# A change to a kernel

A Trainium2 kernel in raw Bass. Each change is traced through the code before it is run; then its result is given, and at the end why.

## The reference

~~~python
import numpy as np
import jax
import jax.numpy as jnp
def _softmax(x, axis=-1):
    return jax.nn.softmax(x, axis=axis)
def _gelu(x):
    return jax.nn.gelu(x, approximate=True)
def _silu(x):
    return jax.nn.silu(x)
def _sigmoid(x):
    return jax.nn.sigmoid(x)
def _layernorm(x, axis=-1, eps=1e-05):
    m = jnp.mean(x, axis=axis, keepdims=True)
    v = jnp.var(x, axis=axis, keepdims=True)
    return (x - m) / jnp.sqrt(v + eps)
def _scatter_add(tgt, idx, src, axis=0):
    return tgt.at[idx].add(src)
def _segment_sum(src, seg, n):
    return jax.ops.segment_sum(src, seg, n)
kernel_name = 'mk_rec_standalone_d1_rec_r8_88d6e7'
def setup_inputs(seed: int=0):
    np.random.seed(seed)
    _w = jnp.asarray
    def _rec_inputs():
        import jax
        import jax.numpy as jnp
        _rk = jax.random.key(seed)
        r_visual = 0.000121155 + 1.00018 * jax.random.normal(jax.random.fold_in(_rk, 1), (2048, 256), jnp.float32)
        r_user_id = jax.random.randint(jax.random.fold_in(_rk, 2), (2048,), 79, 999919, jnp.int32)
        r_hour = jax.random.randint(jax.random.fold_in(_rk, 3), (2048,), 0, 24, jnp.int32)
        r_scale = jax.random.uniform(jax.random.fold_in(_rk, 4), (2048, 1), jnp.float32, 0.0, 0.999884)
        r_gender = jax.random.randint(jax.random.fold_in(_rk, 5), (2048,), 0, 2, jnp.int32)
        r_age = jax.random.randint(jax.random.fold_in(_rk, 6), (2048,), 0, 8, jnp.int32)
        r_attribute = jax.random.randint(jax.random.fold_in(_rk, 7), (2048,), 0, 40, jnp.int32)
        return (r_visual, r_user_id, r_hour, r_scale, r_gender, r_age, r_attribute)
    r_visual, r_user_id, r_hour, r_scale, r_gender, r_age, r_attribute = _rec_inputs()
    def _L0_rec_setup():
        import jax, jax.numpy as jnp
        import numpy as np
        NUM_USERS = 125000
        NUM_AGES = 8
        NUM_ATTR = 40
        FACE_K = 64
        VISUAL_DIM = 256
        HIDDEN = 512
        BATCH = 2048
        VOCAB = NUM_USERS + 24 + 2 + NUM_AGES + NUM_ATTR
        key = jax.random.key(seed)
        ks = jax.random.split(key, 24)
        s = 0.02
        inp = {'user_id': jax.random.randint(ks[0], (BATCH,), 0, NUM_USERS), 'hour': jax.random.randint(ks[1], (BATCH,), 0, 24), 'visual': jax.random.normal(ks[2], (BATCH, VISUAL_DIM), jnp.float32), 'scale': jax.random.uniform(ks[3], (BATCH, 1), jnp.float32), 'gender': jax.random.randint(ks[4], (BATCH,), 0, 2), 'age': jax.random.randint(ks[5], (BATCH,), 0, NUM_AGES), 'attribute': jax.random.randint(ks[6], (BATCH,), 0, NUM_ATTR), 'user_emb': jax.random.normal(ks[7], (NUM_USERS, FACE_K), jnp.float32) * s, 'hour_emb': jax.random.normal(ks[8], (24, FACE_K), jnp.float32) * s, 'gender_emb': jax.random.normal(ks[9], (2, FACE_K), jnp.float32) * s, 'age_emb': jax.random.normal(ks[10], (NUM_AGES, FACE_K), jnp.float32) * s, 'attr_emb': jax.random.normal(ks[11], (NUM_ATTR, FACE_K), jnp.float32) * s, 'visu_w': jax.random.normal(ks[12], (FACE_K, VISUAL_DIM), jnp.float32) * s, 'visu_b': jnp.zeros((FACE_K,), jnp.float32), 'fm_w': jax.random.normal(ks[13], (2, VOCAB), jnp.float32) * s, 'fm_b': jnp.zeros((2,), jnp.float32), 'w1': jax.random.normal(ks[14], (HIDDEN, 6 * FACE_K), jnp.float32) * s, 'b1': jnp.zeros((HIDDEN,), jnp.float32), 'w2': jax.random.normal(ks[15], (HIDDEN, HIDDEN), jnp.float32) * s, 'b2': jnp.zeros((HIDDEN,), jnp.float32), 'w3': jax.random.normal(ks[16], (2, HIDDEN), jnp.float32) * s, 'b3': jnp.zeros((2,), jnp.float32)}
        return inp
    _L0_rec_all = _L0_rec_setup()
    _L0_rec_in = {k: v for k, v in _L0_rec_all.items() if k in ('user_emb', 'hour_emb', 'gender_emb', 'age_emb', 'attr_emb', 'visu_w', 'visu_b', 'fm_w', 'fm_b', 'w1', 'b1', 'w2', 'b2', 'w3', 'b3')}
    del _L0_rec_all
    return {'r_visual': r_visual, 'r_user_id': r_user_id, 'r_hour': r_hour, 'r_scale': r_scale, 'r_gender': r_gender, 'r_age': r_age, 'r_attribute': r_attribute, 'L0_rec_user_emb': _L0_rec_in['user_emb'], 'L0_rec_hour_emb': _L0_rec_in['hour_emb'], 'L0_rec_gender_emb': _L0_rec_in['gender_emb'], 'L0_rec_age_emb': _L0_rec_in['age_emb'], 'L0_rec_attr_emb': _L0_rec_in['attr_emb'], 'L0_rec_visu_w': _L0_rec_in['visu_w'], 'L0_rec_visu_b': _L0_rec_in['visu_b'], 'L0_rec_fm_w': _L0_rec_in['fm_w'], 'L0_rec_fm_b': _L0_rec_in['fm_b'], 'L0_rec_w1': _L0_rec_in['w1'], 'L0_rec_b1': _L0_rec_in['b1'], 'L0_rec_w2': _L0_rec_in['w2'], 'L0_rec_b2': _L0_rec_in['b2'], 'L0_rec_w3': _L0_rec_in['w3'], 'L0_rec_b3': _L0_rec_in['b3']}
def reference(r_visual, r_user_id, r_hour, r_scale, r_gender, r_age, r_attribute, L0_rec_user_emb, L0_rec_hour_emb, L0_rec_gender_emb, L0_rec_age_emb, L0_rec_attr_emb, L0_rec_visu_w, L0_rec_visu_b, L0_rec_fm_w, L0_rec_fm_b, L0_rec_w1, L0_rec_b1, L0_rec_w2, L0_rec_b2, L0_rec_w3, L0_rec_b3):
    import jax
    import jax.numpy as jnp
    def _L0_rec_ref(user_id, hour, visual, scale, gender, age, attribute, user_emb, hour_emb, gender_emb, age_emb, attr_emb, visu_w, visu_b, fm_w, fm_b, w1, b1, w2, b2, w3, b3):
        import jax, jax.numpy as jnp
        import numpy as np
        NUM_USERS = 125000
        NUM_AGES = 8
        NUM_ATTR = 40
        FACE_K = 64
        VISUAL_DIM = 256
        HIDDEN = 512
        BATCH = 2048
        VOCAB = NUM_USERS + 24 + 2 + NUM_AGES + NUM_ATTR
        B = user_id.shape[0]
        cols = jnp.stack([user_id, NUM_USERS + hour, NUM_USERS + 24 + gender, NUM_USERS + 24 + 2 + age, NUM_USERS + 24 + 2 + NUM_AGES + attribute], axis=1)
        linear_part = fm_w[:, cols].sum(axis=2).T + fm_b
        user = user_emb[user_id]
        hr = hour_emb[hour]
        face = jnp.stack([gender_emb[gender], attr_emb[attribute], age_emb[age]], axis=1)
        face = scale[:, None, :] * jnp.tanh(face)
        embeddings = jnp.concatenate([user[:, None, :], hr[:, None, :], face], axis=1)
        so = jnp.square(embeddings.sum(axis=1)) - jnp.square(embeddings).sum(axis=1)
        second_order = 0.5 * so.sum(axis=1)
        fm = linear_part + second_order[:, None]
        vis = visual @ visu_w.T + visu_b
        x = jnp.concatenate([embeddings.reshape(B, 5 * FACE_K), vis], axis=1)
        x = jax.nn.relu(x @ w1.T + b1)
        x = jax.nn.relu(x @ w2.T + b2)
        x = x @ w3.T + b3
        return jax.nn.softmax(fm + x, axis=1)
    y = _L0_rec_ref(r_user_id, r_hour, r_visual, r_scale, r_gender, r_age, r_attribute, L0_rec_user_emb, L0_rec_hour_emb, L0_rec_gender_emb, L0_rec_age_emb, L0_rec_attr_emb, L0_rec_visu_w, L0_rec_visu_b, L0_rec_fm_w, L0_rec_fm_b, L0_rec_w1, L0_rec_b1, L0_rec_w2, L0_rec_b2, L0_rec_w3, L0_rec_b3)
    return y
_drawn_inputs = setup_inputs
def setup_inputs(seed=0):
    import zlib
    import numpy as np
    out = dict(_drawn_inputs(seed))
    spreads = {'L0_rec_visu_b': (0.0, 0.8),
     'L0_rec_fm_b': (0.0, 0.662),
     'L0_rec_b1': (0.0, 0.8),
     'L0_rec_b2': (0.0, 2.0),
     'L0_rec_b3': (0.0, 0.697)}
    factors = {'r_visual': 8.0,
     'r_scale': 8.0,
     'L0_rec_user_emb': 24.539,
     'L0_rec_hour_emb': 25.325,
     'L0_rec_gender_emb': 8.0,
     'L0_rec_age_emb': 8.0,
     'L0_rec_attr_emb': 8.0,
     'L0_rec_visu_w': 8.0,
     'L0_rec_w1': 8.0,
     'L0_rec_w2': 8.0,
     'L0_rec_fm_w': 8.0}
    for name, (base, spread) in spreads.items():
        noise = np.random.default_rng([zlib.crc32(name.encode()), seed]).standard_normal(out[name].shape)
        drawn = base * np.exp(spread * noise) if base else spread * noise
        out[name] = jnp.asarray(drawn.astype(out[name].dtype))
    for name, factor in factors.items():
        out[name] = (out[name] * factor).astype(out[name].dtype)
    return out
~~~

## The kernel

This version passes the check below. Parts that the changes do not touch are left out, as marked.

~~~python
import concourse.bass as bass
from concourse import mybir
from contextlib import ExitStack
P = 128
ROWS = 2048
GROUP = 256
TILES_PER_GROUP = GROUP // P
GROUPS = ROWS // GROUP
TILES = ROWS // P
EMB = 64
VIS = 256
HIDDEN = 512
KT = HIDDEN // P
FIELD_SIZES = (24, 2, 8, 40)
LOOKUP = sum(FIELD_SIZES)
BIAS_ROWS = 2
ROWS_A = LOOKUP + BIAS_ROWS
ROWS_B = LOOKUP - FIELD_SIZES[0]
# ... lines 19 to 28 stand in the diff
    ALU = mybir.AluOpType
    ACT = mybir.ActivationFunctionType
    AX = mybir.AxisListType.X
    ctx = ExitStack()
    with ctx:
        def sb(name, shape, dt=fp32):
            return ctx.enter_context(nc.sbuf_tensor(name, shape, dt))
        def pb(name, shape, dt=fp32):
            return ctx.enter_context(nc.psum_tensor(name, shape, dt))
        def sem(name):
            return ctx.enter_context(nc.semaphore(name))
# ... lines 40 to 74 stand in the diff
        fm_idx = sb("fm_idx", [P, TILES], i32)
        user_rows = sb("user_rows", [P, TILES, EMB])
        fm_rows = sb("fm_rows", [P, TILES, 2])
        user_pad = sb("user_pad", [P, 2, TILES_PER_GROUP, P])
# ... lines 79 to 93 left out
        sum_sq = sb("sum_sq", [P, TILES])
        user_norm = sb("user_norm", [P, TILES])
        scale2 = sb("scale2", [P, TILES])
# ... lines 97 to 102 stand in the diff
        top = sb("top", [P, TILES])
        shifted = sb("shifted", [P, TILES, 2])
        expd = sb("expd", [P, TILES, 2])
        denom = sb("denom", [P, TILES])
        inv = sb("inv", [P, TILES])
        probs = sb("probs", [P, TILES, 2])
# ... lines 109 to 111 left out
        ps_l2 = [pb(f"ps_l2_{j}", [P, HIDDEN]) for j in range(4)]
        ids_in = sem("ids_in")
        first_in = sem("first_in")
        second_in = sem("second_in")
        rest_in = sem("rest_in")
# ... lines 117 to 131 stand in the diff
        out_done = sem("out_done")
        dve_step = sem("dve_step")
        act_step = sem("act_step")
        pool_step = sem("pool_step")
        pad_zeroed = sem("pad_zeroed")
# ... lines 137 to 139 left out
        fold_done = sem("fold_done")
        fold_hi_done = sem("fold_hi_done")
        fold_lo_done = sem("fold_lo_done")
        w1_hi_done = sem("w1_hi_done")
        w1_lo_done = sem("w1_lo_done")
        w2_hi_done = sem("w2_hi_done")
# ... lines 146 to 154 stand in the diff
        hots_ready = sem("hots_ready")
        xa_ready = sem("xa_ready")
        xa_hi_done = sem("xa_hi_done")
# ... lines 158 to 161 left out
        fm_ready = sem("fm_ready")
        fm_face_done = sem("fm_face_done")
        fm_taken = sem("fm_taken")
        l2_ready = sem("l2_ready")
        l2_free = sem("l2_free")
        user_norm_done = sem("user_norm_done")
        sum_sq_done = sem("sum_sq_done")
        logits_shifted = sem("logits_shifted")
# ... lines 170 to 181 stand in the diff
            return bass.ds(g * TILES_PER_GROUP, TILES_PER_GROUP)
# ... lines 183 to 204 stand in the diff
        @block.gpsimd
        def _(pool):
            nc.gpsimd.memset(user_pad[:], 0.0).then_inc(pad_zeroed, 1)
            pool.wait_ge(emb_idx_ready, 1)
            for t in range(TILES):
                g = t // TILES_PER_GROUP
                if t % TILES_PER_GROUP == 0 and g >= 2:
                    pool.wait_ge(user_in[g % 2], 16 * TILES_PER_GROUP * (g // 2))
# ... lines 213 to 217 left out
            for t in range(TILES):
                nc.gpsimd.indirect_dma_start(
                    out=fm_rows[:, t, :], out_offset=None, in_=fm_user,
                    in_offset=bass.IndirectOffsetOnAxis(ap=fm_idx[:, t:t + 1], axis=0),
                ).then_inc(fm_rows_in, 16)
            for p in range(2):
# ... lines 224 to 233 stand in the diff
                nc.gpsimd.tensor_tensor(out=fm_sq[:, part, :], in0=fm_total[:, part, :],
# ... lines 235 to 250 stand in the diff
                              consts[0:ROWS_X, 2:3]).then_inc(scale_parts, 1)
            def pad_copy(g, parity):
                act.wait_ge(user_in[parity], pad_level(g, parity))
                nc.scalar.activation(user_pad[:, parity, :, EMB:P], user_rows[:, tiles(g), :],
# ... lines 255 to 273 stand in the diff
            for k in range(KT):
# ... lines 275 to 315 stand in the diff
        def _(dve):
            linked = [0]
            def link(ins):
# ... lines 319 to 324 stand in the diff
            link(last)
            for n in range(2):
                last = nc.vector.tensor_tensor(id_wrap[:, n, :], id_neg[:, n, :], ids[:], ALU.add)
            link(last)
            nc.vector.tensor_scalar(emb_idx[:], id_wrap[:, 0, :], 0.0, float(USERS - 1), ALU.max,
# ... lines 330 to 337 stand in the diff
                                               scalar=consts[0:ROWS_X, 1:2], in1=sc_raw[:, parity, :],
                                               op0=ALU.mult, op1=ALU.add).then_inc(scale_merged, 1)
                nc.vector.tensor_scalar(r(hot[:, parity, :]), codes[0:ROWS_A, cols(g)],
                                        consts[0:ROWS_A, 0:1], None, ALU.is_equal)
                dve.wait_ge(scale_merged, g + 1)
                nc.vector.scalar_tensor_tensor(out=r(hot_scaled[:, parity, :]), in0=codes[:, cols(g)],
                                               scalar=consts[0:ROWS_X, 0:1], in1=sc_part[:, parity, :],
                                               op0=ALU.is_equal, op1=ALU.mult).then_inc(hots_ready, 1)
            def inputs_lo(g, parity):
                dve.wait_ge(xa_hi_done, g + 1)
                nc.vector.scalar_tensor_tensor(out=r(xa_lo[:, parity, :]), in0=ps_xa[:, 0:GROUP],
                                               scalar=visb[:, 0:1], in1=xa_hi[:, parity, :],
                                               op0=ALU.add, op1=ALU.subtract).then_inc(xa_lo_done, 1)
            def hidden_lo(g, parity):
                for j in range(2):
                    dve.wait_ge(h_hi_done, g * 2 + j + 1)
                    nc.vector.scalar_tensor_tensor(out=r(h_lo[:, parity, 2 * j:2 * j + 2, :]), in0=ps_h[j][:],
                                                   scalar=0.0, in1=h_hi[:, parity, 2 * j:2 * j + 2, :],
                                                   op0=ALU.max, op1=ALU.subtract).then_inc(h_lo_done, 1)
            def fm_take(g, parity):
                dve.wait_ge(fm_ready, g + 1)
                ps = ps_fm[:, 0:TILES_PER_GROUP * FM_COLS].rearrange("p (t c) -> p t c", c=FM_COLS)
                nc.vector.tensor_copy(fm_small[:, tiles(g), :], ps[:, :, 2 * EMB:FM_COLS])
                for t in range(TILES_PER_GROUP):
                    last = nc.vector.tensor_scalar(face_scaled[:, parity, t, :], ps[:, t, EMB:2 * EMB],
                                                   scale_c[:, bass.ds(g * TILES_PER_GROUP + t, 1)], None, ALU.mult)
                last.then_inc(fm_face_done, 1)
                dve.wait_ge(fm_face_done, g + 1)
# ... lines 366 to 425 stand in the diff
            nc.vector.tensor_tensor(norms[:, 0, :], user_norm[:], fm_small[:, :, 2], ALU.add)
            link(nc.vector.tensor_tensor(norms[:, 1, :], scale2[:], fm_small[:, :, 3], ALU.mult))
            link(nc.vector.tensor_tensor(norms[:, 2, :], norms[:, 0, :], norms[:, 1, :], ALU.add))
            link(nc.vector.tensor_tensor(norms[:, 3, :], sum_sq[:], norms[:, 2, :], ALU.subtract))
            for j in range(2):
# ... lines 431 to 449 stand in the diff
                pe.wait_ge(pad_ready, g + 1)
                for t in range(TILES_PER_GROUP):
                    nc.tensor.transpose(ps_xa[:, t * P:(t + 1) * P], user_pad[:, parity, t, :], ident[:])
                for k in range(2):
                    last = nc.tensor.matmul(ps_xa[0:EMB, 0:GROUP], visw[:, k, :], vis_in[:, k, cols(g)],
                                            start=(k == 0), stop=(k == 1))
                last.then_inc(xa_ready, 1)
            def layer1(g, parity):
                pe.wait_ge(hots_ready, g + 1)
                pe.wait_ge(xa_lo_done, g + 1)
                for m in range(KT):
# ... lines 461 to 465 left out
                    nc.tensor.matmul(o, r(w1_hi[:, mc]), r(xa_hi[:, parity, :]), start=False, stop=False)
                    nc.tensor.matmul(o, r(w1_lo[:, mc]), r(xa_hi[:, parity, :]), start=False, stop=False)
                    last = nc.tensor.matmul(o, r(w1_hi[:, mc]), r(xa_lo[:, parity, :]), start=False, stop=True)
# ... lines 469 to 474 stand in the diff
                    nc.tensor.matmul(o, h, r(tab_hi[:]), start=True, stop=False)
                    last = nc.tensor.matmul(o, h, r(tab_lo[:]), start=False, stop=True)
                last.then_inc(fm_ready, 1)
            def layer2(g, parity, t):
# ... lines 479 to 525 stand in the diff
           L0_rec_w3, L0_rec_b3):
    import numpy as np
# ... lines 528 to 530 left out
    visual = np.asarray(r_visual).T.reshape(2, P, ROWS).transpose(1, 0, 2)
    by_tile = lambda a: np.asarray(a).reshape(TILES, P).T
    ids = [np.asarray(a)[None, :] for a in (r_hour, r_gender, r_age, r_attribute)]
    repeated = [np.repeat(a, n, axis=0) for a, n in zip(ids, FIELD_SIZES)]
    code_rows = np.concatenate(repeated + [np.zeros((BIAS_ROWS, ROWS), ids[0].dtype)] + repeated[1:])
# ... lines 536 to 592 stand in the diff
    aps = [nc.dram_tensor(name, a.shape, mybir.dt.from_np(a.dtype), kind="ExternalInput").ap()
           for name, a in arrays.items()]
    out = nc.dram_tensor("out", (P, TILES, 2), mybir.dt.float32, kind="ExternalOutput").ap()
# ... lines 596 to 598 left out
~~~

## The check

Each version is built for the chip and then run in the instruction-level simulator with its race detector on. The run must end, and the outputs must be finite and agree with the reference within bounds. A version can fail by a data race, a semaphore race, a deadlock, NaN or inf, wrong values, a read of memory that it has not written, or a refusal by the build. The simulator fills memory that was never written with NaN and refuses most reads of bytes that still belong to an earlier tile. The race detector takes semaphore waits and drains, with what follows from them, as order. Queue order serves between TensorE's matmuls and transposes, except in the row-tile case below; on another engine it does not order a compute instruction's write after an earlier compute instruction's read, whatever the distance. It also counts as data races, when nothing orders them, two engines on one PSUM bank and 32-partition quadrant, reads included; two matmuls from different row tiles of one tiling mode into one bank and quadrant; and two Pool instructions in which different Q7 cores both read or both write the same 16 partitions, the cores being counted from each operand's start partition. A wait on an engine's compute instruction covers its earlier compute instructions. Most reads of SBUF or PSUM bytes last written under another tensor's name are refused, padding included.

## Change 1, to the kernel above

~~~diff
--- before.py
+++ after.py
@@ -19,10 +19,15 @@
 ROWS_X = ROWS_A + ROWS_B
 USERS = 125000
 VOCAB = USERS + LOOKUP
+WARM_UP = 14
 FM_COLS = 2 * EMB + 4
-def rec_program(nc, visual, user_ids, code_rows, scale_rows, scale_cols, user_emb, fm_user,
-                hidden1_w, fold_w, fold_tables, bias_onehot, b1_row, lookup_rows, linear_rows,
-                visu_w, visu_b, w2, b2_rows, w3, row_consts, identity, out):
+FOLD_COLS = 2 * ROWS_X
+CONST_COLS = 5
+VISW_COLS = 2 * EMB
+SMALL_EARLY = FOLD_COLS + CONST_COLS
+SMALL_LATE = VISW_COLS + 1 + P
+def rec_program(nc, visual, user_ids, lookup_inputs, scale_cols, user_emb, fm_user, hidden1_w, fold_w,
+                small_early, small_late, b1_rows, lookup_tables, w2, out_rows, out):
     fp32 = mybir.dt.float32
     fp32r = mybir.dt.float32r
     i32 = mybir.dt.int32
@@ -40,35 +45,40 @@
         def r(ap):
             return ap.bitcast(fp32r)
         ids = sb("ids", [P, TILES], i32)
-        codes = sb("codes", [ROWS_X, ROWS], i32)
-        scale_b = sb("scale_b", [ROWS_X, ROWS])
+        lookup_in = sb("lookup_in", [ROWS_X, 2, ROWS], i32)
+        codes = lookup_in[:, 0, :]
+        scale_b = lookup_in[:, 1, :].bitcast(fp32)
         scale_c = sb("scale_c", [P, TILES])
         vis_in = sb("vis_in", [P, 2, ROWS])
-        consts = sb("consts", [P, 5])
-        ident = sb("ident", [P, P])
+        early = sb("early", [P, SMALL_EARLY])
+        late = sb("late", [P, SMALL_LATE])
+        fold_t = early[:, 0:FOLD_COLS].rearrange("p (n r) -> p n r", n=2)
+        consts = early[:, FOLD_COLS:SMALL_EARLY]
+        visw = late[:, 0:VISW_COLS].rearrange("p (k d) -> p k d", k=2)
+        visb = late[:, VISW_COLS:VISW_COLS + 1]
+        ident = late[:, VISW_COLS + 1:SMALL_LATE]
+        b1_raw = sb("b1_raw", [2, HIDDEN + ROWS_X])
         w1_raw = sb("w1_raw", [P, HIDDEN])
         fold_w_sb = sb("fold_w_sb", [P, 2, HIDDEN])
-        fold_t = sb("fold_t", [P, 2, ROWS_X])
-        bias_hot = sb("bias_hot", [1, ROWS_X])
-        b1_sb = sb("b1_sb", [1, HIDDEN])
         tab = sb("tab", [ROWS_A, FM_COLS])
-        visw = sb("visw", [P, 2, EMB])
-        visb = sb("visb", [P, 1])
         w2_raw = sb("w2_raw", [P, KT, HIDDEN])
-        b2_raw = sb("b2_raw", [2, HIDDEN])
-        w3_b = sb("w3_b", [P, 2, HIDDEN])
+        out_b = sb("out_b", [P, 3, HIDDEN])
+        b2_b = out_b[:, 0, :]
+        w3_b = out_b[:, 1:3, :]
+        warm = sb("warm", [P, HIDDEN], mybir.dt.bfloat16)
         w1_hi = sb("w1_hi", [P, HIDDEN])
         w1_lo = sb("w1_lo", [P, HIDDEN])
         w2_hi = sb("w2_hi", [P, KT, HIDDEN])
         w2_lo = sb("w2_lo", [P, KT, HIDDEN])
         fold_hi = sb("fold_hi", [ROWS_X, HIDDEN])
         fold_lo = sb("fold_lo", [ROWS_X, HIDDEN])
+        norm_sink = sb("norm_sink", [ROWS_A, 2, EMB])
         tab_hi = sb("tab_hi", [ROWS_A, FM_COLS])
         tab_lo = sb("tab_lo", [ROWS_A, FM_COLS])
-        b2_hi = sb("b2_hi", [2, HIDDEN])
-        b2_tmp = sb("b2_tmp", [2, HIDDEN])
-        b2_split = sb("b2_split", [2, HIDDEN])
-        ones2 = sb("ones2", [2, P])
+        b1_hi = sb("b1_hi", [2, HIDDEN])
+        b1_part = sb("b1_part", [2, HIDDEN])
+        b1_split = sb("b1_split", [2, HIDDEN])
+        b1_onehot = sb("b1_onehot", [2, ROWS_X])
         id_neg = sb("id_neg", [P, 2, TILES])
         id_wrap = sb("id_wrap", [P, 2, TILES])
         emb_idx = sb("emb_idx", [P, TILES], i32)
@@ -97,6 +107,7 @@
         norms = sb("norms", [P, 4, TILES])
         base_lin = sb("base_lin", [P, TILES, 2])
         base = sb("base", [P, TILES, 2])
+        hidden2 = sb("hidden2", [P, 4, HIDDEN])
         dot_sink = sb("dot_sink", [P, 4, 2, HIDDEN])
         mlp = sb("mlp", [P, TILES, 2])
         logits = sb("logits", [P, TILES, 2])
@@ -117,15 +128,14 @@
         vis_first_in = sem("vis_first_in")
         vis_second_in = sem("vis_second_in")
         vis_rest_in = sem("vis_rest_in")
-        consts_in = sem("consts_in")
-        ident_in = sem("ident_in")
-        visw_in = sem("visw_in")
+        early_in = sem("early_in")
+        late_in = sem("late_in")
         w1_in = sem("w1_in")
         fold_in = sem("fold_in")
         tab_in = sem("tab_in")
         w2_in = [sem(f"w2_in{k}") for k in range(2)]
-        w3_in = sem("w3_in")
-        b2_in = sem("b2_in")
+        out_rows_in = sem("out_rows_in")
+        b1_in = sem("b1_in")
         scale_c_in = sem("scale_c_in")
         user_in = [sem(f"user_in{p}") for p in range(2)]
         fm_rows_in = sem("fm_rows_in")
@@ -146,9 +156,10 @@
         w2_lo_done = sem("w2_lo_done")
         tab_hi_done = sem("tab_hi_done")
         tab_lo_done = sem("tab_lo_done")
-        b2_parts_done = sem("b2_parts_done")
-        b2_done = sem("b2_done")
-        ones_done = sem("ones_done")
+        b1_parts_done = sem("b1_parts_done")
+        b1_done = sem("b1_done")
+        warm_zeroed = sem("warm_zeroed")
+        dots_done = sem("dots_done")
         pad_ready = sem("pad_ready")
         scale_parts = sem("scale_parts")
         scale_merged = sem("scale_merged")
@@ -170,12 +181,6 @@
         exp_done = sem("exp_done")
         probs_done = sem("probs_done")
         LOOP_STEPS = GROUPS - 2
-        def in_loop(eng, step):
-            with eng.Fori(0, LOOP_STEPS // 2) as i:
-                for parity in range(2):
-                    step(i * 2 + parity, parity, True, True)
-            step(GROUPS - 2, 0, True, False)
-            step(GROUPS - 1, 1, False, False)
         def cols(g):
             return bass.ds(g * GROUP, GROUP)
         def tiles(g):
@@ -183,22 +188,24 @@
         block = ctx.enter_context(nc.Block())
         @block.sync
         def _(sp):
-            def rows(lo, hi, arrived):
-                sp.dma_start(codes[:, lo:hi], code_rows[:, lo:hi]).then_inc(arrived, 16)
-                sp.dma_start(scale_b[:, lo:hi], scale_rows[:, lo:hi]).then_inc(arrived, 16)
+            def rows(lo, hi, arrived, vis_arrived):
+                sp.dma_start(lookup_in[:, :, lo:hi], lookup_inputs[:, :, lo:hi]).then_inc(arrived, 16)
+                sp.dma_start(vis_in[:, :, lo:hi], visual[:, :, lo:hi]).then_inc(vis_arrived, 16)
             sp.dma_start(ids[:], user_ids).then_inc(ids_in, 16)
-            sp.dma_start(consts[:], row_consts).then_inc(consts_in, 16)
-            rows(0, GROUP, first_in)
-            sp.dma_start(ident[:], identity).then_inc(ident_in, 16)
-            sp.dma_start(vis_in[:, :, 0:GROUP], visual[:, :, 0:GROUP]).then_inc(vis_first_in, 16)
+            sp.dma_start(early[:], small_early).then_inc(early_in, 16)
+            sp.dma_start(fold_w_sb[:], fold_w).then_inc(fold_in, 16)
+            sp.dma_start(b1_raw[:], b1_rows).then_inc(b1_in, 16)
+            sp.dma_start(late[:], small_late).then_inc(late_in, 16)
+            rows(0, GROUP, first_in, vis_first_in)
+            sp.dma_start(w1_raw[:], hidden1_w).then_inc(w1_in, 16)
             for k in range(2):
                 sp.dma_start(w2_raw[:, 2 * k:2 * k + 2, :], w2[:, 2 * k:2 * k + 2, :]).then_inc(w2_in[k], 16)
-            rows(GROUP, 2 * GROUP, second_in)
-            sp.dma_start(vis_in[:, :, GROUP:2 * GROUP], visual[:, :, GROUP:2 * GROUP]).then_inc(vis_second_in, 16)
-            sp.dma_start(w3_b[:], w3.rearrange("(a j) n -> a j n", a=1).to_broadcast([P, 2, HIDDEN])).then_inc(w3_in, 16)
+            rows(GROUP, 2 * GROUP, second_in, vis_second_in)
+            sp.dma_start(tab[:, 0:2 * EMB + 2], lookup_tables).then_inc(tab_in, 16)
             sp.dma_start(scale_c[:], scale_cols).then_inc(scale_c_in, 16)
-            rows(2 * GROUP, ROWS, rest_in)
-            sp.dma_start(vis_in[:, :, 2 * GROUP:ROWS], visual[:, :, 2 * GROUP:ROWS]).then_inc(vis_rest_in, 16)
+            sp.dma_start(out_b[:], out_rows.rearrange("(a j) n -> a j n", a=1)
+                         .to_broadcast([P, 3, HIDDEN])).then_inc(out_rows_in, 16)
+            rows(2 * GROUP, ROWS, rest_in, vis_rest_in)
             sp.wait_ge(probs_done, 1)
             sp.dma_start(out, probs[:]).then_inc(out_done, 16)
             sp.wait_ge(out_done, 16)
@@ -224,10 +231,11 @@
                 pool.wait_ge(user_in[p], 16 * TILES // 2)
             nc.gpsimd.tensor_tensor(out=user_sq[:], in0=user_rows[:], in1=user_rows[:],
                                     op=ALU.mult).then_inc(user_norm_done, 1)
-            half = TILES // 2
-            for n in range(2):
-                part = slice(n * half, (n + 1) * half)
-                pool.wait_ge(fm_taken, (n + 1) * GROUPS // 2)
+            done = 0
+            for n, groups in enumerate((GROUPS - 2, GROUPS)):
+                part = slice(done * TILES_PER_GROUP, groups * TILES_PER_GROUP)
+                done = groups
+                pool.wait_ge(fm_taken, groups + 1)
                 nc.gpsimd.tensor_tensor(out=fm_total[:, part, :], in0=fm_sum[:, part, :],
                                         in1=user_rows[:, part, :], op=ALU.add).then_inc(pool_step, 1)
                 pool.wait_ge(pool_step, n + 1)
@@ -235,16 +243,6 @@
                                         in1=fm_total[:, part, :], op=ALU.mult).then_inc(sum_sq_done, 1)
         @block.scalar
         def _(act):
-            act.dma_start(fold_t[:], fold_tables).then_inc(fold_in, 16)
-            act.dma_start(fold_w_sb[:], fold_w).then_inc(fold_in, 16)
-            act.dma_start(bias_hot[:], bias_onehot).then_inc(fold_in, 16)
-            act.dma_start(b1_sb[:], b1_row).then_inc(fold_in, 16)
-            act.dma_start(visw[:], visu_w).then_inc(visw_in, 16)
-            act.dma_start(visb[:], visu_b).then_inc(visw_in, 16)
-            act.dma_start(w1_raw[:], hidden1_w).then_inc(w1_in, 16)
-            act.dma_start(tab[:, 0:2 * EMB], lookup_rows).then_inc(tab_in, 16)
-            act.dma_start(tab[:, 2 * EMB:2 * EMB + 2], linear_rows).then_inc(tab_in, 16)
-            act.dma_start(b2_raw[:], b2_rows).then_inc(b2_in, 16)
             def scale_split(g, parity):
                 nc.scalar.activation(r(sc_hi[:, parity, :]), scale_b[:, cols(g)], ACT.Copy)
                 nc.scalar.mul(sc_raw[:, parity, :], scale_b[:, cols(g)],
@@ -255,19 +253,22 @@
                                      ACT.Copy).then_inc(pad_ready, 1)
             def pad_level(g, parity):
                 return (g - parity) * (16 * TILES_PER_GROUP // 2) + 16 * TILES_PER_GROUP
-            act.wait_ge(fold_in, 64)
+            act.wait_ge(early_in, 16)
             nc.scalar.activation(fold_t[EMB:P, 0, :], fold_t[EMB:P, 0, :], ACT.Tanh)
             nc.scalar.activation(fold_t[:, 1, :], fold_t[:, 1, :], ACT.Tanh).then_inc(tables_tanh, 1)
+            act.wait_ge(b1_in, 16)
+            nc.scalar.activation(r(b1_onehot[:]), b1_raw[:, HIDDEN:HIDDEN + ROWS_X], ACT.Copy)
+            nc.scalar.activation(r(b1_hi[:]), b1_raw[:, 0:HIDDEN], ACT.Copy)
+            nc.scalar.mul(b1_part[:], b1_raw[:, 0:HIDDEN], consts[0:2, 3:4]).then_inc(b1_parts_done, 1)
+            act.wait_ge(first_in, 16)
+            scale_split(0, 0)
+            act.wait_ge(pad_zeroed, 1)
+            pad_copy(0, 0)
+            act.wait_ge(fold_done, 1)
+            nc.scalar.activation(r(fold_hi[:]), ps_l2[0][0:ROWS_X, :], ACT.Copy).then_inc(fold_hi_done, 1)
             act.wait_ge(w1_in, 16)
             nc.scalar.activation(r(w1_hi[:]), w1_raw[:], ACT.Copy).then_inc(w1_hi_done, 1)
-            act.wait_ge(consts_in, 16)
-            act.wait_ge(first_in, 32)
-            scale_split(0, 0)
-            act.wait_ge(fold_done, 1)
-            nc.scalar.activation(r(fold_hi[:]), ps_l2[0][0:ROWS_X, :], ACT.Copy).then_inc(fold_hi_done, 1)
-            act.wait_ge(pad_zeroed, 1)
-            pad_copy(0, 0)
-            act.wait_ge(visw_in, 32)
+            act.wait_ge(late_in, 16)
             act.wait_ge(xa_ready, 1)
             nc.scalar.activation(r(xa_hi[:, 0, :]), ps_xa[:, 0:GROUP], ACT.Identity,
                                  bias=visb[:, 0:1]).then_inc(xa_hi_done, 1)
@@ -275,41 +276,39 @@
                 if k % 2 == 0:
                     act.wait_ge(w2_in[k // 2], 16)
                 nc.scalar.activation(r(w2_hi[:, k, :]), w2_raw[:, k, :], ACT.Copy).then_inc(w2_hi_done, 1)
-            act.wait_ge(b2_in, 16)
-            nc.scalar.activation(r(b2_hi[:]), b2_raw[:], ACT.Copy)
-            nc.scalar.mul(b2_tmp[:], b2_raw[:], consts[0:2, 4:5]).then_inc(b2_parts_done, 1)
-            act.wait_ge(tab_in, 32)
-            nc.scalar.activation(tab[:, EMB:2 * EMB], tab[:, EMB:2 * EMB], ACT.Tanh).then_inc(act_step, 1)
-            act.wait_ge(act_step, 1)
-            nc.scalar.activation(dot_sink[0:ROWS_A, 3, 0, 0:EMB], tab[:, 0:EMB], ACT.Square,
-                                 accum_out=tab[:, 2 * EMB + 2:2 * EMB + 3])
-            nc.scalar.activation(dot_sink[0:ROWS_A, 3, 1, 0:EMB], tab[:, EMB:2 * EMB], ACT.Square,
-                                 accum_out=tab[:, 2 * EMB + 3:2 * EMB + 4]).then_inc(act_step, 1)
-            act.wait_ge(act_step, 2)
-            nc.scalar.activation(r(tab_hi[:]), tab[:], ACT.Copy).then_inc(tab_hi_done, 1)
-            act.wait_ge(second_in, 32)
-            scale_split(1, 1)
-            pad_copy(1, 1)
             def hidden_hi(g, parity):
                 for j in range(2):
                     act.wait_ge(h_ready, g * 2 + j + 1)
                     nc.scalar.activation(r(h_hi[:, parity, 2 * j:2 * j + 2, :]), ps_h[j][:],
                                          ACT.Relu).then_inc(h_hi_done, 1)
             hidden_hi(0, 0)
-            def step(g, parity, front, codes_ahead):
-                if not front:
-                    return
+            pad_copy(1, 1)
+            act.wait_ge(second_in, 16)
+            scale_split(1, 1)
+            act.wait_ge(tab_in, 16)
+            nc.scalar.activation(tab[:, EMB:2 * EMB], tab[:, EMB:2 * EMB], ACT.Tanh).then_inc(act_step, 1)
+            act.wait_ge(act_step, 1)
+            nc.scalar.activation(norm_sink[:, 0, :], tab[:, 0:EMB], ACT.Square,
+                                 accum_out=tab[:, 2 * EMB + 2:2 * EMB + 3])
+            nc.scalar.activation(norm_sink[:, 1, :], tab[:, EMB:2 * EMB], ACT.Square,
+                                 accum_out=tab[:, 2 * EMB + 3:2 * EMB + 4]).then_inc(act_step, 1)
+            act.wait_ge(act_step, 2)
+            nc.scalar.activation(r(tab_hi[:]), tab[:], ACT.Copy).then_inc(tab_hi_done, 1)
+            def step(g, parity, codes_ahead):
                 nxt = 1 - parity
                 act.wait_ge(xa_ready, g + 2)
                 nc.scalar.activation(r(xa_hi[:, nxt, :]), ps_xa[:, 0:GROUP], ACT.Identity,
                                      bias=visb[:, 0:1]).then_inc(xa_hi_done, 1)
                 if codes_ahead:
                     pad_copy(g + 2, parity)
-                    act.wait_ge(rest_in, 32)
+                    act.wait_ge(rest_in, 16)
                     act.wait_ge(scale_merged, g + 1)
                     scale_split(g + 2, parity)
                 hidden_hi(g + 1, nxt)
-            in_loop(act, step)
+            with act.Fori(0, LOOP_STEPS // 2) as i:
+                for parity in range(2):
+                    step(i * 2 + parity, parity, True)
+            step(GROUPS - 2, 0, False)
             act.wait_ge(logits_shifted, 1)
             nc.scalar.activation(expd[:], shifted[:], ACT.Exp).then_inc(exp_done, 1)
         @block.vector
@@ -319,6 +318,7 @@
                 linked[0] += 1
                 ins.then_inc(dve_step, 1)
                 dve.wait_ge(dve_step, linked[0])
+            nc.vector.memset(warm[:], 0.0).then_inc(warm_zeroed, 1)
             dve.wait_ge(ids_in, 16)
             for n, size in enumerate((USERS, VOCAB)):
                 last = nc.vector.tensor_scalar(id_neg[:, n, :], ids[:], 0.0, float(size), ALU.is_lt, ALU.mult)
@@ -330,8 +330,9 @@
                                     ALU.min).then_inc(emb_idx_ready, 1)
             nc.vector.tensor_scalar(fm_idx[:], id_wrap[:, 1, :], 0.0, float(VOCAB - 1), ALU.max,
                                     ALU.min).then_inc(fm_idx_ready, 1)
-            nc.vector.memset(ones2[:], 1.0).then_inc(ones_done, 1)
             nc.vector.memset(inv[:], 0.0).then_inc(l2_free, 4)
+            nc.vector.memset(denom[:], 0.0).then_inc(dots_done, 4)
+            nc.vector.memset(top[:], 0.0).then_inc(fm_taken, 1)
             def make_hots(g, parity):
                 dve.wait_ge(scale_parts, g + 1)
                 nc.vector.scalar_tensor_tensor(out=sc_part[:, parity, :], in0=sc_hi[:, parity, :],
@@ -366,60 +367,62 @@
                 nc.vector.tensor_tensor(out=fm_sum[:, tiles(g), :], in0=ps[:, :, 0:EMB],
                                         in1=face_scaled[:, parity, :, :], op=ALU.add).then_inc(fm_taken, 1)
             def output_dots(g, parity, t):
+                slot = 2 * parity + t
                 dve.wait_ge(l2_ready, g * 2 + t + 1)
-                dve.wait_ge(l2_free, g * 2 + t + 1)
+                dve.wait_ge(dots_done, g * 2 + t + 1)
+                nc.vector.tensor_tensor(out=hidden2[:, slot, :], in0=ps_l2[slot][:], in1=b2_b,
+                                        op=ALU.add).then_inc(l2_free, 1)
+                dve.wait_ge(l2_free, g * 2 + t + 5)
                 for j in range(2):
                     last = nc.vector.scalar_tensor_tensor(
-                        out=dot_sink[:, 2 * parity + t, j, :], in0=ps_l2[2 * parity + t][:], scalar=0.0, in1=w3_b[:, j, :],
+                        out=dot_sink[:, slot, j, :], in0=hidden2[:, slot, :], scalar=0.0, in1=w3_b[:, j, :],
                         op0=ALU.max, op1=ALU.mult, accum_out=mlp[:, bass.ds(g * 2 + t, 1), j])
-                last.then_inc(l2_free, 1)
-            dve.wait_ge(consts_in, 16)
-            dve.wait_ge(first_in, 32)
+                last.then_inc(dots_done, 1)
+            dve.wait_ge(b1_parts_done, 1)
+            nc.vector.scalar_tensor_tensor(out=r(b1_split[:]), in0=b1_hi[:], scalar=consts[0:2, 4:5],
+                                           in1=b1_part[:], op0=ALU.mult, op1=ALU.add).then_inc(b1_done, 1)
+            dve.wait_ge(first_in, 16)
             make_hots(0, 0)
-            dve.wait_ge(w1_hi_done, 1)
-            nc.vector.tensor_tensor(r(w1_lo[:]), w1_raw[:], w1_hi[:], ALU.subtract).then_inc(w1_lo_done, 1)
             dve.wait_ge(fold_hi_done, 1)
             nc.vector.tensor_tensor(r(fold_lo[:]), ps_l2[0][0:ROWS_X, :], fold_hi[:],
                                     ALU.subtract).then_inc(fold_lo_done, 1)
-            dve.wait_ge(visw_in, 32)
+            dve.wait_ge(w1_hi_done, 1)
+            nc.vector.tensor_tensor(r(w1_lo[:]), w1_raw[:], w1_hi[:], ALU.subtract).then_inc(w1_lo_done, 1)
             inputs_lo(0, 0)
             for k in range(KT):
                 dve.wait_ge(w2_hi_done, k + 1)
                 nc.vector.tensor_tensor(r(w2_lo[:, k, :]), w2_raw[:, k, :], w2_hi[:, k, :],
                                         ALU.subtract).then_inc(w2_lo_done, 1)
-            dve.wait_ge(b2_parts_done, 1)
-            nc.vector.scalar_tensor_tensor(out=r(b2_split[:]), in0=b2_hi[:], scalar=consts[0:2, 3:4],
-                                           in1=b2_tmp[:], op0=ALU.mult, op1=ALU.add).then_inc(b2_done, 1)
+            hidden_lo(0, 0)
+            dve.wait_ge(second_in, 16)
+            make_hots(1, 1)
             dve.wait_ge(tab_hi_done, 1)
             nc.vector.tensor_tensor(r(tab_lo[:]), tab[:], tab_hi[:], ALU.subtract).then_inc(tab_lo_done, 1)
-            hidden_lo(0, 0)
-            dve.wait_ge(second_in, 32)
-            make_hots(1, 1)
             dve.wait_ge(scale_c_in, 16)
-            fm_take(0, 0)
-            dve.wait_ge(w3_in, 16)
-            def step(g, parity, front, codes_ahead):
+            dve.wait_ge(out_rows_in, 16)
+            def step(g, parity):
                 nxt = 1 - parity
-                if front:
-                    inputs_lo(g + 1, nxt)
-                    if codes_ahead:
-                        dve.wait_ge(rest_in, 32)
-                        dve.wait_ge(fm_ready, g + 1)
-                        make_hots(g + 2, parity)
+                inputs_lo(g + 1, nxt)
                 output_dots(g, parity, 0)
-                if front:
-                    hidden_lo(g + 1, nxt)
-                    fm_take(g + 1, nxt)
+                fm_take(g, parity)
+                dve.wait_ge(rest_in, 16)
+                make_hots(g + 2, parity)
+                hidden_lo(g + 1, nxt)
                 output_dots(g, parity, 1)
             with dve.Fori(0, LOOP_STEPS // 2) as i:
                 for parity in range(2):
-                    step(i * 2 + parity, parity, True, True)
-            step(GROUPS - 2, 0, True, False)
+                    step(i * 2 + parity, parity)
+            inputs_lo(GROUPS - 1, 1)
+            fm_take(GROUPS - 2, 0)
+            fm_take(GROUPS - 1, 1)
+            output_dots(GROUPS - 2, 0, 0)
+            hidden_lo(GROUPS - 1, 1)
+            output_dots(GROUPS - 2, 0, 1)
             dve.wait_ge(user_norm_done, 1)
             nc.vector.reduce_sum(user_norm[:], user_sq[:], axis=AX)
             nc.vector.tensor_tensor(scale2[:], scale_c[:], scale_c[:], ALU.mult)
             dve.wait_ge(fm_rows_in, 16 * TILES)
-            dve.wait_ge(fm_taken, GROUPS)
+            dve.wait_ge(fm_taken, GROUPS + 1)
             nc.vector.tensor_tensor(base_lin[:], fm_small[:, :, 0:2], fm_rows[:], ALU.add)
             dve.wait_ge(sum_sq_done, 2)
             link(nc.vector.reduce_sum(sum_sq[:], fm_sq[:], axis=AX))
@@ -431,19 +434,17 @@
                 last = nc.vector.scalar_tensor_tensor(out=base[:, :, j], in0=norms[:, 3, :], scalar=0.5,
                                                       in1=base_lin[:, :, j], op0=ALU.mult, op1=ALU.add)
             link(last)
-            step(GROUPS - 1, 1, False, False)
-            dve.wait_ge(l2_free, 4 + TILES)
+            output_dots(GROUPS - 1, 1, 0)
+            output_dots(GROUPS - 1, 1, 1)
+            dve.wait_ge(dots_done, 4 + TILES)
             link(nc.vector.tensor_tensor(logits[:], mlp[:], base[:], ALU.add))
             link(nc.vector.tensor_tensor(top[:], logits[:, :, 0], logits[:, :, 1], ALU.max))
-            for j in range(2):
-                last = nc.vector.tensor_tensor(shifted[:, :, j], logits[:, :, j], top[:], ALU.subtract)
-            last.then_inc(logits_shifted, 1)
+            both = lambda x: x[:].rearrange("p (t a) -> p t a", a=1).to_broadcast([P, TILES, 2])
+            nc.vector.tensor_tensor(shifted[:], logits[:], both(top), ALU.subtract).then_inc(logits_shifted, 1)
             dve.wait_ge(exp_done, 1)
             link(nc.vector.tensor_tensor(denom[:], expd[:, :, 0], expd[:, :, 1], ALU.add))
             link(nc.vector.reciprocal(inv[:], denom[:]))
-            for j in range(2):
-                last = nc.vector.tensor_tensor(probs[:, :, j], expd[:, :, j], inv[:], ALU.mult)
-            last.then_inc(probs_done, 1)
+            nc.vector.tensor_tensor(probs[:], expd[:], both(inv), ALU.mult).then_inc(probs_done, 1)
         @block.tensor
         def _(pe):
             def front(g, parity):
@@ -469,6 +470,9 @@
                     if m % 2 == 1:
                         last.then_inc(h_ready, 1)
             def lookups(g, parity):
+                pe.wait_ge(tab_lo_done, 1)
+                pe.wait_ge(hots_ready, g + 1)
+                pe.wait_ge(fm_taken, g + 1)
                 for t in range(TILES_PER_GROUP):
                     o = ps_fm[:, t * FM_COLS:(t + 1) * FM_COLS]
                     h = r(hot[:, parity, t * P:(t + 1) * P])
@@ -479,47 +483,52 @@
                 pe.wait_ge(l2_free, g * 2 + t + 1)
                 o = ps_l2[2 * parity + t][:]
                 tc = slice(t * P, (t + 1) * P)
-                nc.tensor.matmul(o, r(ones2[:]), r(b2_split[:]), start=True, stop=False)
                 for k in range(KT):
                     if t == 0 and k % 2 == 0:
                         pe.wait_ge(h_lo_done, g * 2 + k // 2 + 1)
                     hi = r(h_hi[:, parity, k, tc])
                     lo = r(h_lo[:, parity, k, tc])
-                    nc.tensor.matmul(o, hi, r(w2_hi[:, k, :]), start=False, stop=False)
+                    nc.tensor.matmul(o, hi, r(w2_hi[:, k, :]), start=(k == 0), stop=False)
                     nc.tensor.matmul(o, hi, r(w2_lo[:, k, :]), start=False, stop=False)
                     last = nc.tensor.matmul(o, lo, r(w2_hi[:, k, :]), start=False, stop=(k == KT - 1))
                 last.then_inc(l2_ready, 1)
+            pe.wait_ge(warm_zeroed, 1)
+            for _ in range(WARM_UP):
+                nc.tensor.matmul(ps_l2[3][:], warm[:, 0:P], warm[:], start=True, stop=True)
             pe.wait_ge(tables_tanh, 1)
+            pe.wait_ge(fold_in, 16)
             o = ps_l2[0][0:ROWS_X, :]
             for n in range(2):
                 nc.tensor.matmul(o, fold_t[:, n, :], fold_w_sb[:, n, :], start=(n == 0), stop=False)
-            nc.tensor.matmul(o, bias_hot[:], b1_sb[:], start=False, stop=True).then_inc(fold_done, 1)
-            pe.wait_ge(ident_in, 16)
-            pe.wait_ge(visw_in, 32)
+            pe.wait_ge(b1_done, 1)
+            nc.tensor.matmul(o, r(b1_onehot[:]), r(b1_split[:]), start=False, stop=True).then_inc(fold_done, 1)
+            pe.wait_ge(late_in, 16)
             pe.wait_ge(vis_first_in, 16)
             front(0, 0)
             pe.wait_ge(fold_lo_done, 1)
             pe.wait_ge(w1_lo_done, 1)
             layer1(0, 0)
-            pe.wait_ge(tab_lo_done, 1)
-            lookups(0, 0)
             pe.wait_ge(vis_second_in, 16)
-            pe.wait_ge(ones_done, 1)
-            pe.wait_ge(b2_done, 1)
+            def step(g, parity):
+                nxt = 1 - parity
+                if parity == 1:
+                    pe.wait_ge(vis_rest_in, 16)
+                front(g + 1, nxt)
+                if isinstance(g, int):
+                    lookups(g, parity)
+                    lookups(g + 1, nxt)
+                layer2(g, parity, 0)
+                if not isinstance(g, int):
+                    lookups(g, parity)
+                layer1(g + 1, nxt)
+                layer2(g, parity, 1)
             pe.wait_ge(w2_lo_done, KT)
-            def step(g, parity, front_too, _):
-                nxt = 1 - parity
-                if front_too:
-                    if parity == 1:
-                        pe.wait_ge(vis_rest_in, 16)
-                    front(g + 1, nxt)
-                layer2(g, parity, 0)
-                if front_too:
-                    layer1(g + 1, nxt)
-                    pe.wait_ge(fm_taken, g + 1)
-                    lookups(g + 1, nxt)
-                layer2(g, parity, 1)
-            in_loop(pe, step)
+            with pe.Fori(0, LOOP_STEPS // 2) as i:
+                for parity in range(2):
+                    step(i * 2 + parity, parity)
+            step(GROUPS - 2, 0)
+            layer2(GROUPS - 1, 1, 0)
+            layer2(GROUPS - 1, 1, 1)
 def kernel(r_visual, r_user_id, r_hour, r_scale, r_gender, r_age, r_attribute, L0_rec_user_emb,
            L0_rec_hour_emb, L0_rec_gender_emb, L0_rec_age_emb, L0_rec_attr_emb, L0_rec_visu_w,
            L0_rec_visu_b, L0_rec_fm_w, L0_rec_fm_b, L0_rec_w1, L0_rec_b1, L0_rec_w2, L0_rec_b2,
@@ -536,57 +545,54 @@
     scale = np.asarray(r_scale).reshape(1, ROWS)
     scale_rows = np.concatenate([np.ones((FIELD_SIZES[0], ROWS), f32), np.repeat(scale, ROWS_B, axis=0),
                                  np.ones((BIAS_ROWS, ROWS), f32), np.repeat(scale, ROWS_B, axis=0)])
+    lookup_inputs = np.stack([code_rows, scale_rows.view(np.int32)], axis=1)
     numbers = [np.arange(n) for n in FIELD_SIZES]
-    row_consts = np.zeros((P, 5), f32)
-    row_consts[0:ROWS_X, 0] = np.concatenate(numbers + [np.zeros(BIAS_ROWS)] + numbers[1:])
-    row_consts[0:ROWS_A, 1] = 1.0
-    row_consts[ROWS_A:ROWS_X, 1] = -1.0
-    row_consts[ROWS_A:ROWS_X, 2] = 1.0
-    row_consts[0:2, 3] = (1.0, -1.0)
-    row_consts[0:2, 4] = (0.0, 1.0)
+    consts = np.zeros((P, CONST_COLS), f32)
+    consts[0:ROWS_X, 0] = np.concatenate(numbers + [np.zeros(BIAS_ROWS)] + numbers[1:])
+    consts[0:ROWS_A, 1] = 1.0
+    consts[ROWS_A:ROWS_X, 1] = -1.0
+    consts[ROWS_A:ROWS_X, 2] = 1.0
+    consts[0:2, 3] = (0.0, 1.0)
+    consts[0:2, 4] = (1.0, -1.0)
     w1t = np.asarray(L0_rec_w1).T
     user_w, hour_w, gender_w, attr_w, age_w, vis_w = (w1t[n * EMB:(n + 1) * EMB] for n in range(6))
-    hidden1_w = np.concatenate([vis_w, user_w])
     fold_w = np.stack([np.concatenate([hour_w, age_w]), np.concatenate([gender_w, attr_w])], axis=1)
     hour, gender, age, attr = (np.asarray(a) for a in (L0_rec_hour_emb, L0_rec_gender_emb,
                                                        L0_rec_age_emb, L0_rec_attr_emb))
     starts = np.cumsum((0,) + FIELD_SIZES)
     fold_tables = np.zeros((P, 2, ROWS_X), f32)
-    lookup_rows = np.zeros((ROWS_A, 2 * EMB), f32)
-    for n, (table, place) in enumerate(((hour, (0, 0)), (gender, (0, 1)), (age, (EMB, 0)), (attr, (EMB, 1)))):
-        top, pair = place
+    lookup_tables = np.zeros((ROWS_A, 2 * EMB + 2), f32)
+    for n, (table, top, pair) in enumerate(((hour, 0, 0), (gender, 0, 1), (age, EMB, 0), (attr, EMB, 1))):
         at = starts[n]
         fold_tables[top:top + EMB, pair, at:at + len(table)] = table.T
-        lookup_rows[at:at + len(table), (0 if n == 0 else EMB):][:, :EMB] = table
+        lookup_tables[at:at + len(table), min(n, 1) * EMB:(min(n, 1) + 1) * EMB] = table
         if n:
             at += ROWS_A - FIELD_SIZES[0]
             fold_tables[top:top + EMB, pair, at:at + len(table)] = table.T
-    bias_onehot = np.zeros((1, ROWS_X), f32)
-    bias_onehot[0, LOOKUP] = 1.0
     fm_rows = np.asarray(L0_rec_fm_w).T
-    linear_rows = np.concatenate([fm_rows[USERS:], np.asarray(L0_rec_fm_b)[None, :], np.asarray(L0_rec_b3)[None, :]])
+    lookup_tables[0:LOOKUP, 2 * EMB:] = fm_rows[USERS:]
+    lookup_tables[LOOKUP, 2 * EMB:] = L0_rec_fm_b
+    lookup_tables[LOOKUP + 1, 2 * EMB:] = L0_rec_b3
+    b1_rows = np.zeros((2, HIDDEN + ROWS_X), f32)
+    b1_rows[:, 0:HIDDEN] = L0_rec_b1
+    b1_rows[:, HIDDEN + LOOKUP] = 1.0
+    visu_w = np.asarray(L0_rec_visu_w).T.reshape(2, P, EMB).transpose(1, 0, 2)
+    visu_b = np.concatenate([np.asarray(L0_rec_visu_b), np.zeros(EMB, f32)])[:, None]
     arrays = {
         "visual": visual,
         "user_ids": by_tile(r_user_id),
-        "code_rows": code_rows,
-        "scale_rows": scale_rows,
+        "lookup_inputs": lookup_inputs,
         "scale_cols": by_tile(r_scale),
         "user_emb": L0_rec_user_emb,
         "fm_user": fm_rows,
-        "hidden1_w": hidden1_w,
+        "hidden1_w": np.concatenate([vis_w, user_w]),
         "fold_w": fold_w,
-        "fold_tables": fold_tables,
-        "bias_onehot": bias_onehot,
-        "b1_row": np.asarray(L0_rec_b1)[None, :],
-        "lookup_rows": lookup_rows,
-        "linear_rows": linear_rows,
-        "visu_w": np.asarray(L0_rec_visu_w).T.reshape(2, P, EMB).transpose(1, 0, 2),
-        "visu_b": np.concatenate([np.asarray(L0_rec_visu_b), np.zeros(EMB, f32)])[:, None],
+        "small_early": np.concatenate([fold_tables.reshape(P, -1), consts], axis=1),
+        "small_late": np.concatenate([visu_w.reshape(P, -1), visu_b, np.eye(P, dtype=f32)], axis=1),
+        "b1_rows": b1_rows,
+        "lookup_tables": lookup_tables,
         "w2": np.asarray(L0_rec_w2).T.reshape(KT, P, HIDDEN).transpose(1, 0, 2),
-        "b2_rows": np.repeat(np.asarray(L0_rec_b2)[None, :], 2, axis=0),
-        "w3": L0_rec_w3,
-        "row_consts": row_consts,
-        "identity": np.eye(P, dtype=f32),
+        "out_rows": np.concatenate([np.asarray(L0_rec_b2)[None, :], L0_rec_w3]),
     }
     arrays = {name: np.ascontiguousarray(a) for name, a in arrays.items()}
     nc = bacc.Bacc("TRN2", target_bir_lowering=False, num_devices=1)
~~~

### Trace

**Step 1, the diff in order.**
- Constants: `WARM_UP`, `FOLD_COLS`=252 (`ROWS_X`=126), `SMALL_EARLY`=257, `SMALL_LATE`=257. The signature has merged inputs.
- Buffers: `lookup_in`, `early`, `late`, `out_b` are cut into views. `b1_*`, `warm`, `norm_sink`, `hidden2` are new; the b2 split and `ones2` are gone.
- Semaphores: `early_in`, `late_in`, `b1_in`, `out_rows_in`, `warm_zeroed`, `dots_done`, `b1_parts_done`, `b1_done`.
- sync: all plain loads move here. Pool: `fm_taken` parts become 12 and 4 tiles.
- ACT: b1 split, reordered prologue, norms into `norm_sink`.
- DVE: three priming memsets, `output_dots` through `hidden2`, `fm_take(g)` in step g, new tail, broadcast operands.
- PE: warm-up into `ps_l2[3]`, fp32r b1 matmul, lookups moved, no b2 matmul.
- Host: packing.

**Step 2, host packing.** The dict order is visual, user_ids, lookup_inputs, scale_cols, user_emb, fm_user, hidden1_w, fold_w, small_early, small_late, b1_rows, lookup_tables, w2, out_rows. This equals the parameter order. `np.stack(..., axis=1)` gives [126,2,2048], and the `.view(np.int32)` of f32 is undone by `.bitcast(fp32)`. Hour goes to columns 0:64, the other tables to 64:128, and linear weights and biases to 128:130. `visu_w.reshape(P, -1)` is k-major, as `"p (k d) -> p k d"` reads it. The packing is consistent.

**Step 3, does b1 come out right?** Consts column 3 is (0,1), so `b1_part` is (0, b1). Column 4 is (1,-1), so `b1_split` is (hi, b1-hi). Both one-hot rows hold 1 at column 74, giving hi+lo in fold row 74. The fp32r matmul operands are both written through `r(...)`. DVE waits `b1_parts_done`, which follows ACT's `early_in` and `b1_in` waits, so `b1_hi` and `consts` are covered. PE waits `b1_done` and, for the fold itself, `tables_tanh` and `fold_in`.

**Step 4, bytes read before they are written?** `tab` columns 0:130 come by DMA (`tab_in`, 16). Columns 130 and 131 come from `accum_out`, and `tab_hi` waits `act_step` 2. `out_b` is waited on before the DVE loop, `late` by ACT and PE. `warm` is zeroed under `warm_zeroed`. `visb` reaches DVE through `xa_hi_done`, after ACT's `late_in`. All views keep their owner's name.

**Step 5, the layer-2 banks and `hidden2`.** Let n=2g+t, slot = n mod 4. PE waits `l2_free>=n+1`; the memset gives 4 and each add 1, so n=4 needs 5, the add of n=0. n=15 needs 16, the add of n=11. DVE waits `dots_done>=n+1`: at n=4 this is 5, the dots of n=0, which closes the overwrite of `hidden2` and of `dot_sink`. The read of `hidden2` waits `l2_free>=n+5`, met exactly by this add. The end waits `dots_done>=20` = 4+16. The first layer-2 matmul has `start=(k == 0)`, so dropping the b2 matmul leaves no stale sum. `relu(ps+b2)*w3` uses row 0 for b2 and rows 1:3 for w3. One input is PSUM and one SBUF.

**Step 6, shared banks at the start.** The fold uses `ps_l2[0]`: ACT reads after `fold_done`, DVE after `fold_hi_done`, and PE waits `fold_lo_done` before anything that reuses it. Warm-up writes `ps_l2[3]`, which only later TensorE instructions overwrite before DVE reads; matmuls complete in program order, as the Trainium skill's TensorE page states.

**Step 7, `ps_fm` and the lookups.** In the loop PE does front(g+1), layer2(g,0), lookups(g), layer1(g+1), layer2(g,1). Lookups(g) waits `fm_taken>=g+1`: g=0 needs 1, the memset of `top`; g=1 needs 2, take 0; g=3 needs 4, takes 0 to 2. In the tail lookups(6) needs 7 and lookups(7) needs 8, take 6, which DVE does ahead of any wait on layer2(6). `isinstance(g, int)` is true only for the static call `step(GROUPS - 2, 0)`, `i * 2 + parity` being a loop expression. Each group is therefore looked up once: 0 to 5 in the loop, 6 and 7 after.

**Step 8, is DVE's overwrite of `hot` and `sc_part` ordered?** `make_hots(g+2)` follows `fm_take(g)`, which waits `fm_ready>=g+1`. That covers PE's lookups(g) and the earlier layer1(g), hence the reads of `hot` and `hot_scaled`. PE had waited `hots_ready>=g+1`, so DVE's own read of `sc_part` for group g is complete too; queue order alone is not relied on. `face_scaled` two groups back is covered through lookups(g)'s `fm_taken` wait. ACT's `sc_hi`/`sc_raw` rewrite waits `scale_merged>=g+1`.

**Step 9, the remaining reused buffers.**
- `ps_xa`: front(g+1) follows layer1(g), which waited `xa_lo_done>=g+1`, itself after `xa_hi_done`.
- `ps_h`: layer1(g+1) follows layer2(g,0), which waited `h_lo_done` up to 2g+2.
- `h_hi`, `h_lo`: rewriting waits on layer1(g+1), after layer2(g-1,1) on PE.
- `user_pad`: `pad_copy(g+2)` follows `xa_ready>=g+2`, so front(g) is done. `pad_copy(1,1)` follows the `pad_zeroed` wait on the same engine.
- `vis_in`: front(1) has `vis_second_in`; front(2) comes at parity 1 after `vis_rest_in`.

**Step 10, can the new prologue hang?** DVE publishes `emb_idx_ready` before waiting for b1, so ACT's `pad_copy(0,0)` gets its rows. `fold_done` needs `b1_done`, from DVE after `b1_parts_done`, which ACT gives earlier. Then front(0), xa, layer1(0) and w2 follow. ACT does hidden_hi(0), pad_copy(1), split(1), tab. PE's front(1) needs `pad_ready` 2, behind the waits for `vis_second_in` and `w2_lo_done`. Lookups(0) needs `tab_lo_done`, after DVE's `make_hots(1,1)`, which needs split(1). In loop step 0 DVE waits for xa 1, l2 0, `fm_ready` 1, `scale_parts` 3 and then layer1(1); PE and ACT reach each without waiting for a later DVE item. In the tail, DVE's two takes come before `output_dots(6)`, and PE issues both lookups before layer2(6,0); `l2_free` 13 needs the add of n=8, from step 4. No cycle appears.

**Step 11, Pool.** The first part waits `fm_taken` 7 (memset and takes 0 to 5) and reads tiles 0:12. The second waits 9 and reads 12:16. Both increment `sum_sq_done`, and DVE waits 2. All operands start at partition 0, so each core keeps its own partitions.

**Step 12, final DVE code.** The early memsets of `top`, `denom` and `inv` are far behind completed waits (`fm_taken` 9, `dots_done` 20, `l2_free`). `user_norm`, `scale2` and `base_lin` precede the linked `sum_sq` reduction. `both(top)` and `both(inv)` are step-0 reads of [P,16] as [P,16,2], each after a `link`; only inputs repeat. `exp_done` guards `expd`.

**Step 13, space and left-out lines.** The named SBUF buffers come to roughly 170 KiB per partition, well below 208 KiB. `ps_xa` and `ps_fm` allocations and part of layer1 are unprinted and unchanged.

**Step 14, weighing.** No fault was met. The riskiest new access is DVE's write of `hidden2` over a slot still being reduced, closed by `dve.wait_ge(dots_done, g * 2 + t + 1)`. Next is the moved lookup, closed by `pe.wait_ge(fm_taken, g + 1)`. What remains open is the builder's acceptance of dynamic slices on the views and of the fp32r matmul ending an fp32 group; no rule in the Trainium skill forbids either. The forecast is that the version will pass.

Verdict before the run: it passes the check (chance of passing: 87 in 100).

### Result

The version passed the check.

## Why change 1 passed

A near version gave wrong values:

~~~text
output 0 (2048, 2): relative error 9.384e-02 (under 2e-2 is asked for); farthest at (330, 1): 0.7890025973320007 for 0.16007786989212036
~~~

From that version to this one:

~~~diff
--- before.py
+++ after.py
@@ -23,5 +23,5 @@
 FM_COLS = 2 * EMB + 4
 FOLD_COLS = 2 * ROWS_X
-CONST_COLS = 4
+CONST_COLS = 5
 VISW_COLS = 2 * EMB
 SMALL_EARLY = FOLD_COLS + CONST_COLS
@@ -380,5 +380,5 @@
                 last.then_inc(dots_done, 1)
             dve.wait_ge(b1_parts_done, 1)
-            nc.vector.scalar_tensor_tensor(out=r(b1_split[:]), in0=b1_hi[:], scalar=consts[0:2, 1:2],
+            nc.vector.scalar_tensor_tensor(out=r(b1_split[:]), in0=b1_hi[:], scalar=consts[0:2, 4:5],
                                            in1=b1_part[:], op0=ALU.mult, op1=ALU.add).then_inc(b1_done, 1)
             dve.wait_ge(first_in, 16)
@@ -554,4 +554,5 @@
     consts[ROWS_A:ROWS_X, 2] = 1.0
     consts[0:2, 3] = (0.0, 1.0)
+    consts[0:2, 4] = (1.0, -1.0)
     w1t = np.asarray(L0_rec_w1).T
     user_w, hour_w, gender_w, attr_w, age_w, vis_w = (w1t[n * EMB:(n + 1) * EMB] for n in range(6))
~~~

The easiest place to break was the new two-row split of b1, because its sum depends on signs held in a constants column. ACT makes `b1_hi` and then `b1_part`, the product of b1 and `consts[0:2, 3:4]` = (0, 1), so (0, b1). DVE then multiplies `b1_hi` by `scalar=consts[0:2, 4:5]`, which `consts[0:2, 4] = (1.0, -1.0)` fills. The rows are hi and b1 - hi. Both one-hot rows select fold row 74, so the matmul adds hi + lo, that is b1 once, there.

The near version used `consts[0:2, 1:2]`. Column 1 is 1.0 for all rows below `ROWS_A`, so its rows were hi and hi + b1. The folded bias became 2·hi + b1, about three times b1. Every batch row selects that bias, so the hidden-1 sums before the relu all shift by about 2·b1. That yields finite but wrong output, as the message shows: relative error 9.384e-02, with 0.789 for 0.160 at (330, 1). The numbers of the split come from the code; the message names only the output.

The semaphores are the same in both versions, so no order changes there. The other risky reuses close by waits: `hidden2` by `dve.wait_ge(dots_done, g * 2 + t + 1)` and `ps_fm` by `pe.wait_ge(fm_taken, g + 1)`.

On a chip. No chip run of this version is shown, and a pass in the simulator leaves that open.

The trace in hindsight. Step 3 decided the place that the near version breaks: it worked out (0, b1) and (hi, b1-hi) and their sum in row 74. Steps 5 and 7 closed the slot and lookup reuse, and their counts recompute: 4 + n + 1 = n + 5, and lookups(7) needs 8 = 1 + takes 0 to 6. Step 13's space total rests partly on left-out allocations. The result settles both doubts of step 14: the builder accepted the dynamic slices on views and the fp32r matmul that ends an fp32 group.

To carry over. When a bias is split into high and low rows through per-row constants, evaluate each row from the host values of the exact column read and check that the rows sum to the bias once.
